# Attention slot schedule: K projection moved within and across slots on three engines, layer-norm and router-exp work split onto a late ScalarE plan

A Trainium2 kernel in raw Bass, reviewed for correctness before it was run.

## The reference

~~~python
import numpy as np
import jax
import jax.numpy as jnp
def _softmax(x, axis=-1):
    return jax.nn.softmax(x, axis=axis)
def _gelu(x):
    return jax.nn.gelu(x, approximate=True)
def _silu(x):
    return jax.nn.silu(x)
def _sigmoid(x):
    return jax.nn.sigmoid(x)
def _layernorm(x, axis=-1, eps=1e-05):
    m = jnp.mean(x, axis=axis, keepdims=True)
    v = jnp.var(x, axis=axis, keepdims=True)
    return (x - m) / jnp.sqrt(v + eps)
def _scatter_add(tgt, idx, src, axis=0):
    return tgt.at[idx].add(src)
def _segment_sum(src, seg, n):
    return jax.ops.segment_sum(src, seg, n)
kernel_name = 'mk_sandwich_d1_jaxref_r8_27681c'
def setup_inputs(seed: int=0):
    np.random.seed(seed)
    _w = jnp.asarray
    def _L0_attn_setup():
        import jax, jax.numpy as jnp
        import numpy as np
        BLOCK = 32
        NUM_HEADS = 16
        HEAD_DIM = 128
        FP4_GRID = jnp.array([0.0, 0.5, 1.0, 1.5, 2.0, 3.0, 4.0, 6.0], dtype=jnp.float32)
        def quantize_to_mxfp4(w, block_size=BLOCK):
            D, F = w.shape
            blocks = w.reshape(D // block_size, block_size, F)
            amax = jnp.max(jnp.abs(blocks), axis=1)
            e = jnp.floor(jnp.log2(jnp.maximum(amax, 1e-12) / 6.0))
            scale = jnp.exp2(e)
            v = blocks / scale[:, None, :]
            idx = jnp.argmin(jnp.abs(jnp.abs(v)[..., None] - FP4_GRID), axis=-1)
            codes = jnp.sign(v) * FP4_GRID[idx]
            return (codes.reshape(D, F).astype(jnp.float32), scale.astype(jnp.float32))
        def _mxfp4_matmul(x, codes, scales, block_size=BLOCK):
            w = codes * jnp.repeat(scales, block_size, axis=0)
            return x @ w
        key = jax.random.key(seed)
        ks = jax.random.split(key, 9)
        B, S, D = (2, 256, 256)
        feat = NUM_HEADS * HEAD_DIM
        x = jax.random.normal(ks[0], (B, S, D), dtype=jnp.float32)
        def make_w(k, din, dout):
            w = jax.random.normal(k, (din, dout), dtype=jnp.float32) * (1.0 / np.sqrt(din))
            return quantize_to_mxfp4(w, BLOCK)
        wq_codes, wq_scales = make_w(ks[1], D, feat)
        wk_codes, wk_scales = make_w(ks[2], D, feat)
        wv_codes, wv_scales = make_w(ks[3], D, feat)
        wo_codes, wo_scales = make_w(ks[4], feat, D)
        bq = jnp.zeros((feat,), jnp.float32)
        bk = jnp.zeros((feat,), jnp.float32)
        bv = jnp.zeros((feat,), jnp.float32)
        bo = jnp.zeros((D,), jnp.float32)
        return {'x': x, 'wq_codes': wq_codes, 'wq_scales': wq_scales, 'bq': bq, 'wk_codes': wk_codes, 'wk_scales': wk_scales, 'bk': bk, 'wv_codes': wv_codes, 'wv_scales': wv_scales, 'bv': bv, 'wo_codes': wo_codes, 'wo_scales': wo_scales, 'bo': bo}
    _L0_attn_in = _L0_attn_setup()
    def _L0_ffn_setup():
        import jax, jax.numpy as jnp
        import numpy as np
        TOP_K = 6
        N_GROUP = 8
        TOPK_GROUP = 3
        CAPACITY = 96
        RSF = 1.0
        key = jax.random.key(seed)
        ks = jax.random.split(key, 8)
        B, S, H = (1, 512, 256)
        E, M = (64, 176)
        MS = 352
        sc = 0.02
        return {'hidden_states': jax.random.normal(ks[0], (B, S, H), jnp.float32), 'gate_weight': jax.random.normal(ks[1], (E, H), jnp.float32) * sc, 'Wg': jax.random.normal(ks[2], (E, M, H), jnp.float32) * sc, 'Wu': jax.random.normal(ks[3], (E, M, H), jnp.float32) * sc, 'Wd': jax.random.normal(ks[4], (E, H, M), jnp.float32) * sc, 'Sg': jax.random.normal(ks[5], (MS, H), jnp.float32) * sc, 'Su': jax.random.normal(ks[6], (MS, H), jnp.float32) * sc, 'Sd': jax.random.normal(ks[7], (H, MS), jnp.float32) * sc}
    _L0_ffn_in = _L0_ffn_setup()
    _d = {'L0_attn_x': _L0_attn_in['x'], 'L0_attn_wq_codes': _L0_attn_in['wq_codes'], 'L0_attn_wq_scales': _L0_attn_in['wq_scales'], 'L0_attn_bq': _L0_attn_in['bq'], 'L0_attn_wk_codes': _L0_attn_in['wk_codes'], 'L0_attn_wk_scales': _L0_attn_in['wk_scales'], 'L0_attn_bk': _L0_attn_in['bk'], 'L0_attn_wv_codes': _L0_attn_in['wv_codes'], 'L0_attn_wv_scales': _L0_attn_in['wv_scales'], 'L0_attn_bv': _L0_attn_in['bv'], 'L0_attn_wo_codes': _L0_attn_in['wo_codes'], 'L0_attn_wo_scales': _L0_attn_in['wo_scales'], 'L0_attn_bo': _L0_attn_in['bo'], 'L0_ffn_gate_weight': _L0_ffn_in['gate_weight'], 'L0_ffn_Wg': _L0_ffn_in['Wg'], 'L0_ffn_Wu': _L0_ffn_in['Wu'], 'L0_ffn_Wd': _L0_ffn_in['Wd'], 'L0_ffn_Sg': _L0_ffn_in['Sg'], 'L0_ffn_Su': _L0_ffn_in['Su'], 'L0_ffn_Sd': _L0_ffn_in['Sd']}
    _x0 = _d['L0_attn_x']
    _d['L0_attn_x'] = jax.random.normal(jax.random.fold_in(jax.random.key(seed), 1), (16, 256, 256), dtype=_x0.dtype)
    del _x0
    return _d
def reference(L0_attn_x, L0_attn_wq_codes, L0_attn_wq_scales, L0_attn_bq, L0_attn_wk_codes, L0_attn_wk_scales, L0_attn_bk, L0_attn_wv_codes, L0_attn_wv_scales, L0_attn_bv, L0_attn_wo_codes, L0_attn_wo_scales, L0_attn_bo, L0_ffn_gate_weight, L0_ffn_Wg, L0_ffn_Wu, L0_ffn_Wd, L0_ffn_Sg, L0_ffn_Su, L0_ffn_Sd):
    def _L0_attn_ref(x, wq_codes, wq_scales, bq, wk_codes, wk_scales, bk, wv_codes, wv_scales, bv, wo_codes, wo_scales, bo):
        import jax, jax.numpy as jnp
        import numpy as np
        BLOCK = 32
        NUM_HEADS = 16
        HEAD_DIM = 128
        FP4_GRID = jnp.array([0.0, 0.5, 1.0, 1.5, 2.0, 3.0, 4.0, 6.0], dtype=jnp.float32)
        def quantize_to_mxfp4(w, block_size=BLOCK):
            D, F = w.shape
            blocks = w.reshape(D // block_size, block_size, F)
            amax = jnp.max(jnp.abs(blocks), axis=1)
            e = jnp.floor(jnp.log2(jnp.maximum(amax, 1e-12) / 6.0))
            scale = jnp.exp2(e)
            v = blocks / scale[:, None, :]
            idx = jnp.argmin(jnp.abs(jnp.abs(v)[..., None] - FP4_GRID), axis=-1)
            codes = jnp.sign(v) * FP4_GRID[idx]
            return (codes.reshape(D, F).astype(jnp.float32), scale.astype(jnp.float32))
        def _mxfp4_matmul(x, codes, scales, block_size=BLOCK):
            w = codes * jnp.repeat(scales, block_size, axis=0)
            return x @ w
        B, S, D = x.shape
        q = _mxfp4_matmul(x, wq_codes, wq_scales) + bq
        k = _mxfp4_matmul(x, wk_codes, wk_scales) + bk
        v = _mxfp4_matmul(x, wv_codes, wv_scales) + bv
        q = q.reshape(B, S, NUM_HEADS, HEAD_DIM)
        k = k.reshape(B, S, NUM_HEADS, HEAD_DIM)
        v = v.reshape(B, S, NUM_HEADS, HEAD_DIM)
        scores = jnp.einsum('bqhd,bkhd->bhqk', q, k) / jnp.sqrt(jnp.float32(HEAD_DIM))
        attn = jax.nn.softmax(scores, axis=-1)
        out = jnp.einsum('bhqk,bkhd->bqhd', attn, v).reshape(B, S, NUM_HEADS * HEAD_DIM)
        return _mxfp4_matmul(out, wo_codes, wo_scales) + bo
    def _L0_ffn_ref(hidden_states, gate_weight, Wg, Wu, Wd, Sg, Su, Sd):
        import jax, jax.numpy as jnp
        import numpy as np
        TOP_K = 6
        N_GROUP = 8
        TOPK_GROUP = 3
        CAPACITY = 96
        RSF = 1.0
        B, S, H = hidden_states.shape
        E, M, _ = Wg.shape
        K, NG, TG, C = (TOP_K, N_GROUP, TOPK_GROUP, CAPACITY)
        x = hidden_states.reshape(-1, H)
        T = x.shape[0]
        logits = x.astype(jnp.float32) @ gate_weight.astype(jnp.float32).T
        scores = jax.nn.softmax(logits, axis=-1)
        group_scores = scores.reshape(T, NG, E // NG).max(axis=-1)
        _, gidx = jax.lax.top_k(group_scores, TG)
        gmask = jnp.zeros((T, NG), scores.dtype).at[jnp.arange(T)[:, None], gidx].set(1.0)
        smask = jnp.repeat(gmask, E // NG, axis=1)
        tmp_scores = jnp.where(smask > 0, scores, 0.0)
        topk_w, topk_i = jax.lax.top_k(tmp_scores, K)
        topk_w = topk_w * RSF
        flat = topk_i.reshape(-1)
        oh = jax.nn.one_hot(flat, E, dtype=jnp.int32)
        pos = jnp.sum(jnp.cumsum(oh, axis=0) * oh, axis=-1) - 1
        slot = flat * C + jnp.minimum(pos, C - 1)
        tok = jnp.arange(T * K) // K
        buf = jnp.zeros((E * C, H), x.dtype).at[slot].set(x[tok]).reshape(E, C, H)
        g = jnp.einsum('ech,emh->ecm', buf, Wg)
        u = jnp.einsum('ech,emh->ecm', buf, Wu)
        out = jnp.einsum('ecm,ehm->ech', jax.nn.silu(g) * u, Wd).reshape(E * C, H)
        yk = out[slot].reshape(T, K, H)
        y = jnp.sum(yk * topk_w[..., None].astype(yk.dtype), axis=1)
        shared = jax.nn.silu(x @ Sg.T) * (x @ Su.T) @ Sd.T
        return (y + shared).reshape(B, S, H)
    x = L0_attn_x
    x = x + _layernorm(_L0_attn_ref(_layernorm(x, axis=-1), L0_attn_wq_codes, L0_attn_wq_scales, L0_attn_bq, L0_attn_wk_codes, L0_attn_wk_scales, L0_attn_bk, L0_attn_wv_codes, L0_attn_wv_scales, L0_attn_bv, L0_attn_wo_codes, L0_attn_wo_scales, L0_attn_bo), axis=-1)
    x = x + _layernorm(_L0_ffn_ref(_layernorm(x, axis=-1), L0_ffn_gate_weight, L0_ffn_Wg, L0_ffn_Wu, L0_ffn_Wd, L0_ffn_Sg, L0_ffn_Su, L0_ffn_Sd), axis=-1)
    return x
_drawn_inputs = setup_inputs
def setup_inputs(seed=0):
    import zlib
    import numpy as np
    out = dict(_drawn_inputs(seed))
    spreads = {'L0_attn_bq': (0.0, 0.1),
     'L0_attn_bk': (0.0, 0.1),
     'L0_attn_bv': (0.0, 0.1),
     'L0_attn_bo': (0.0, 0.1)}
    factors = {}
    for name, (base, spread) in spreads.items():
        noise = np.random.default_rng([zlib.crc32(name.encode()), seed]).standard_normal(out[name].shape)
        drawn = base * np.exp(spread * noise) if base else spread * noise
        out[name] = jnp.asarray(drawn.astype(out[name].dtype))
    for name, factor in factors.items():
        out[name] = (out[name] * factor).astype(out[name].dtype)
    return out
~~~

## The kernel before

This version passed the check below.

Parts that the change does not touch are left out, as marked.

~~~python
from contextlib import ExitStack
import concourse.bass as bass
from concourse import mybir
F32 = mybir.dt.float32
F16 = mybir.dt.float16
U32 = mybir.dt.uint32
I32 = mybir.dt.int32
ALU = mybir.AluOpType
ACT = mybir.ActivationFunctionType
AX = mybir.AxisListType.X
NP = 8
NH = 16
NI = NP * NH
NU = 2 * NI
D = 256
E = 64
CAP = 96
NST = 3
SCALE = 128.0 ** -0.5
SX, SW, SQ, SV, SP_, SO = 4.0, 4.0, 16.0, 2.0, 64.0, 128.0
SG, SA = 64.0, 64.0
EPS = 1e-5
RSQRT_MAGIC = float(0x5F3759DF)
NOSIGN = 0x7FFF7FFF
FAR = 1.0e6
ROW = D + E + 1
NRING = 6
NB = 6
class Chain:
    def __init__(self, sem, plan):
        self.sem, self.plan, self.n = sem, plan, 0
    def step(self, engine, slot, fn, waits=()):
        before = self.n
        self.n += 1
        def run(eng):
            eng.wait_ge(self.sem, before)
            for s, v in waits:
                eng.wait_ge(s, v)
            fn(eng).then_inc(self.sem, 1)
        self.plan[engine].setdefault(slot, []).append(run)
        return self.n
def build(nc, x, wc, wsc, wo_c, wo_s, bqkv, bo, gateT, sguT, sdT, ewT, ewd, out):
    ctx = ExitStack()
    with ctx:
        def sb(name, shape, dt=F32):
            return ctx.enter_context(nc.sbuf_tensor(name, shape, dt))
        def sem(name):
            return ctx.enter_context(nc.semaphore(name))
        bank = [ctx.enter_context(nc.psum_tensor(f"bank{i}", [128, 512], F32)) for i in range(8)]
        bS, bPT, bO, bACC, bP0, bP1 = bank[0:2], bank[2], bank[3], bank[4:6], bank[6], bank[7]
        Hd = nc.dram_tensor("Hd", [4096, D], F32, kind="Internal").ap()
        Xd = nc.dram_tensor("Xd", [4096, D], F32, kind="Internal").ap()
        BUF = nc.dram_tensor("BUF", [CAP * E, ROW], F32, kind="Internal").ap()
        Y = [nc.dram_tensor(f"Y{i}", [4096, D], F32, kind="Internal").ap() for i in range(2)]
        X = sb("X", [128, 4, 4, D])
        W = sb("W", [128, 4, 2, 4096], F16)
        SC_ = sb("SC_", [128, NST, 512])
        SS_ = sb("SS_", [128, NST, 512])
        XN = sb("XN", [128, 4, D])
        RB = sb("RB", [128, 8192])
        RBh = RB[:, :].bitcast(F16)
        XT = RBh[:, 0:4096].rearrange("p (b l c n) -> p b l c n", b=2, l=2, c=2)
        QK = RBh[:, 4096:8192].rearrange("p (b m l n) -> p b m l n", b=2, m=2, l=2)
        V = RBh[:, 8192:16384].rearrange("p (b l t n) -> p b l t n", b=2, l=2, t=4)
        P = sb("P", [128, 2, 512])
        PT = sb("PT", [128, 2, 2, 512], F16)
        O = sb("O", [128, 2, 2, 256], F16)
        A = sb("A", [128, 4, D])
        RT = sb("RT", [128, 2, 4, ROW])
        HT = sb("HT", [128, 2, 2, 4096], F16)
# ... lines 71 to 87 left out
        mv = sb("mv", [128, 2, 4, 2])
        nw = sb("nw", [128, 2, 4, 4])
        gm0 = sb("gm0", [128, 4])
        gm1 = sb("gm1", [128, 4])
# ... lines 92 to 103 left out
        M = sb("M", [128, 4, E], F16)
        MC = sb("MC", [128, E], F16)
        Ms = sb("Ms", [128, E])
        L = sb("L", [128, E])
# ... lines 108 to 113 left out
        KP = Sx
# ... lines 115 to 119 left out
        def take(n, dt=F32):
            a = Wf[:, at[0]:at[0] + n]
            at[0] += n
            return a if dt == F32 else a.bitcast(dt)
        sgf = take(1408).rearrange("p (m c n) -> p m c n", m=2, c=2)
        sdf = take(768).rearrange("p (j n) -> p j n", j=3)
# ... lines 126 to 132 left out
        BE = take(NB * ROW).rearrange("p (b n) -> p b n", b=NB)
        BT = take(2 * 192).rearrange("p (b n) -> p b n", b=2)
        sl2 = take(2 * 192).rearrange("p (b n) -> p b n", b=2)
        ac2 = take(2 * 192).rearrange("p (b j n) -> p b j n", b=2, j=2)
        OW = take(4 * 256).rearrange("p (b n) -> p b n", b=4)
        OUT95 = take(256)
        LB = take(ROW)
# ... lines 140 to 143 left out
        EG = RB[:, 0:NRING * 704].rearrange("p (b n) -> p b n", b=NRING)
        ED = RB[:, NRING * 704:NRING * (704 + 512)].rearrange("p (b n) -> p b n", b=NRING)
# ... lines 146 to 148 left out
        lix = sb("lix", [64, 1], U32)
        names = ("c0 cg cd gt S nm e r pn pt ph pl pv oh ol wo q qh ql k kh kl v vh vl xc po fc wm wh wl "
                 "lf lc fd hd bi yi dd lb sw swh swl sg ssl saf sah sal sdn sy et ebt eg esl eac eo eow wix wt wtc").split()
        s = {n: sem(f"s_{n}") for n in names + ["mx"]}
        s_x = [sem(f"s_x{i}") for i in range(4)]
        s_st = [sem(f"s_st{i}") for i in range(NST)]
        s_x1 = [sem(f"s_x1{i}") for i in range(2)]
        s_sc = [sem(f"s_sc{i}") for i in range(2)]
        s_ew = [sem(f"s_ew{i}") for i in range(NRING)]
        s_be = [sem(f"s_be{i}") for i in range(NB)]
        s_ya = [sem(f"s_ya{i}") for i in range(2)]
        s_o95 = [sem(f"s_o95{i}") for i in range(4)]
        s_ys = [sem(f"s_ys{i}") for i in range(2)]
        s_fl = [sem(f"s_fl{i}") for i in range(3)]
        s_fo = [sem(f"s_fo{i}") for i in range(2)]
        plan = {k: {} for k in ("pe", "act", "dve", "pool", "sp")}
        XC, PO, LC = Chain(s["xc"], plan), Chain(s["po"], plan), Chain(s["lc"], plan)
        FC = [Chain(s["fc"], plan), Chain(s["fd"], plan)]
        PRO = -1
        END = NU + 3
        def stats(ch, which, slots, src, waits=()):
            v, y, a, b = (nw[:, which, k, :] for k in range(4))
            def bn(eng):
                for t in range(4):
                    r = eng.bn_stats(st[:, which, t, :], src(t))
                return r
            def ag(eng):
                for t in range(4):
                    r = eng.bn_aggr(mv[:, which, t, :], st[:, which, t, :])
                return r
            ch.step("dve", slots[0], bn, waits)
            ch.step("dve", slots[0], ag)
            ch.step("dve", slots[1], lambda e: e.tensor_scalar(v, mv[:, which, :, 1], EPS, None, ALU.add))
            ch.step("dve", slots[1], lambda e: e.tensor_scalar(y.bitcast(I32), v.bitcast(I32), -0.5, RSQRT_MAGIC,
                                                              ALU.mult, ALU.add))
            for k in range(3):
                sl_ = slots[1 + k]
                ch.step("dve", sl_, lambda e: e.tensor_tensor(a, y, y, ALU.mult))
                ch.step("dve", sl_, lambda e: e.scalar_tensor_tensor(out=b, in0=a, scalar=-0.5, in1=v,
                                                                     op0=ALU.mult, op1=ALU.mult))
                ch.step("dve", sl_, lambda e: e.scalar_tensor_tensor(out=y, in0=b, scalar=1.5, in1=y,
                                                                     op0=ALU.add, op1=ALU.mult))
        def normal(ch, which, slot, dst, src, waits=()):
            y, b = nw[:, which, 1, :], nw[:, which, 3, :]
            ch.step("dve", slot, lambda e: e.scalar_tensor_tensor(out=b, in0=mv[:, which, :, 0], scalar=-1.0, in1=y,
                                                                 op0=ALU.mult, op1=ALU.mult))
            def f(eng):
                for t in range(4):
                    r = eng.activation(dst(t), src(t), ACT.Identity, bias=nw[:, which, 3, t:t + 1],
                                       scale=nw[:, which, 1, t:t + 1])
                return r
            return ch.step("act", slot if slot < 0 or slot >= 1000 else slot + 1, f, waits)
        p1_busy = {}
        def turn(ch, slot, src, c, dst, waits=(), wr=()):
            def pe(eng):
                for t in range(4):
                    r = eng.transpose(bP1[:, t * 128:(t + 1) * 128], src(t, c), ident[:, :])
                return r
            ch.step("pe", slot, pe, waits)
            ch.step("act", slot + 1 if slot >= 0 else slot,
                    lambda e: e.activation(dst(0), bP1[:, :], ACT.Copy, scale=SX), wr)
            n = ch.step("dve", slot + 1 if slot >= 0 else slot,
                        lambda e: e.scalar_tensor_tensor(out=dst(1), in0=bP1[:, :], scalar=SX, in1=dst(0),
                                                         op0=ALU.mult, op1=ALU.subtract))
            p1_busy[slot] = (ch.sem, n)
        def k_read(slot):
            return (s["kl"], min(NI, slot // 2 + 2))
        xt_ready = {}
        def x_jobs(bp):
            g = bp % 4
            base = (bp - 1) * 32
            def load(eng):
                if bp >= 4:
                    eng.wait_ge(s_x1[bp % 2], 16 * ((bp - 4) // 2 + 1))
                eng.dma_start(X[:, g, :, :], x[bp * 512:(bp + 1) * 512, :].rearrange("(t p) d -> p t d", p=128)
                              ).then_inc(s_x[g], 16)
            plan["sp"].setdefault(PRO if bp < 3 else base, []).append(load)
            sl_ = [PRO] * 8 if bp == 0 else [base + k for k in (2, 3, 4, 5, 6, 11, 13)]
            stats(XC, 0, sl_, lambda t: X[:, g, t, :], [(s_x[g], 16 * (bp // 4 + 1))])
# ... lines 228 to 238 left out
        def w_job(n):
# ... lines 240 to 254 left out
            cnt = 2 * (n // NST + 1)
            plan["sp"].setdefault(slot, []).append(load)
            if m < 3:
                o = c * 2048 + chn * 512
# ... lines 259 to 264 left out
            def high(eng):
                eng.wait_ge(s["wm"], n + 1)
                eng.activation(hi, SC_[:, b, :], ACT.Copy, scale=SW).then_inc(s["wh"], 1)
            def low(eng):
                eng.wait_ge(s["wh"], n + 1)
                eng.scalar_tensor_tensor(out=lo, in0=SC_[:, b, :], scalar=SW, in1=hi,
# ... lines 271 to 278 left out
            now = n < 14
            plan["pool"].setdefault(slot, []).append(scaled)
            plan["act"].setdefault(slot if now else slot + 1, []).append(high)
            plan["dve"].setdefault(slot if now else slot + 2, []).append(low)
            w_ready[wjobs[n]] = n + 1
        def flag_jobs():
            def rows(eng):
                eng.wait_ge(s["lf"], 32)
                return eng.tensor_reduce(low1, lowbits, AX, ALU.max)
            LC.step("dve", 25, rows)
            LC.step("pe", 27, lambda e: e.transpose(bP1[0:1, 0:128], low1, ident[:, :]), [k_read(27)])
            n = LC.step("dve", 28, lambda e: e.tensor_reduce(low2, bP1[0:1, 0:128], AX, ALU.max))
            p1_busy[27] = (LC.sem, n)
            return LC.step("dve", 28, lambda e: e.tensor_scalar(low3, low2, 1.0, None, ALU.min))
        ht_ready, acc_free, m_ready = {}, {}, {}
        def post_jobs(bp):
            g, base = bp % 4, (bp + 1) * 32
            rt = bp % 2
            def at_(k):
                return base + k
            for h in range(2):
                acc_free[(bp, h)] = PO.step(
# ... lines 301 to 307 left out
            for h in range(2):
                PO.step("pool", at_(9 + h), lambda e, h=h: e.tensor_tensor(
                    X[:, g, 2 * h:2 * h + 2, :], X[:, g, 2 * h:2 * h + 2, :], A[:, 2 * h:2 * h + 2, :], ALU.add))
            stats(PO, 1, [at_(k) for k in (11, 12, 12, 13)], lambda t: X[:, g, t, :])
# ... lines 312 to 315 left out
            def store(eng, n=n):
# ... lines 317 to 321 left out
                eng.dma_start(Hd[bp * 512:(bp + 1) * 512, :].rearrange("(t p) d -> p t d", p=128),
                              RT[:, rt, :, 0:D]).then_inc(s["hd"], 16)
            plan["sp"].setdefault(at_(14), []).append(store)
            for c in range(2):
                w = [k_read(at_(15 + 2 * c))]
# ... lines 327 to 329 left out
            def logits(eng):
                for t in range(4):
                    k = 0
                    for c in range(2):
                        for a, b in ((0, 0), (0, 1), (1, 0)):
                            r = eng.matmul(bP1[:, t * E:(t + 1) * E],
                                           HT[:, a, c, bp * 512 + t * 128:bp * 512 + (t + 1) * 128],
                                           gT[:, b, c, :], start=(k == 0), stop=(k == 5))
                            k += 1
                return r
            PO.step("pe", at_(21), logits, [k_read(at_(21)), (s["c0"], 4)])
            lg = bP1[:, 0:4 * E].rearrange("p (t e) -> p t e", t=4)
            PO.step("dve", at_(22), lambda e: e.tensor_reduce(gm0[:, :], lg, AX, ALU.max, negate=True))
            PO.step("dve", at_(22), lambda e: e.tensor_scalar(gm1[:, :], gm0[:, :], 1.0 / (SX * SG), None, ALU.mult))
            def gexp(eng):
                for t in range(4):
                    r = eng.activation(Sx[:, t, :], bP1[:, t * E:(t + 1) * E], ACT.Exp, bias=gm1[:, t:t + 1],
                                       scale=1.0 / (SX * SG), accum_out=gsum[:, t:t + 1])
                return r
            n = PO.step("act", at_(22), gexp)
            p1_busy[at_(21)] = (PO.sem, n)
            PO.step("dve", at_(23), lambda e: e.reciprocal(grec[:, :], gsum[:, :]))
            PO.step("dve", at_(23), lambda e: e.tensor_tensor(Sx[:, :, :], Sx[:, :, :],
                                                              grec[:, :].unsqueeze(2).broadcast_to([128, 4, E]), ALU.mult))
            PO.step("dve", at_(23), lambda e: e.tensor_reduce(
                gs[:, :, :], Sx[:, :, :].rearrange("p t (g k) -> p t g k", k=8), AX, ALU.max))
            def four(f):
                def run(eng):
                    for t in range(4):
                        r = f(eng, t)
                    return r
                return run
            PO.step("dve", at_(24), four(lambda e, t: e.max(g8[:, t, :], gs[:, t, :])))
            PO.step("dve", at_(24), four(lambda e, t: e.max_index(gi[:, t, :], g8[:, t, :], gs[:, t, :])))
            PO.step("dve", at_(24), lambda e: e.tensor_tensor(
# ... lines 365 to 382 left out
            def pos(eng):
                for t in range(4):
# ... lines 385 to 388 left out
                    r = eng.matmul(o, tri[:, :], M[:, t, :], start=False, stop=True)
                return r
            PO.step("pe", at_(29), pos, [k_read(at_(29))])
            pp = bP1[:, 0:4 * E].rearrange("p (t e) -> p t e", t=4)
            PO.step("dve", at_(30), lambda e: e.scalar_tensor_tensor(
# ... lines 394 to 407 left out
            for t in range(4):
                for k in range(6):
                    def scatter(eng, t=t, k=k, n=n):
                        eng.wait_ge(s["po"], n)
                        eng.wait_ge(s["bi"], 16 * 4)
                        eng.indirect_dma_start(BUF, bass.IndirectOffsetOnAxis(ap=ix[:, rt, t, k:k + 1], axis=0),
                                               RT[:, rt, t, :], None, bounds_check=CAP * E - 1, oob_is_err=False
                                               ).then_inc(s_sc[rt], 16)
                    plan["pool"].setdefault(at_(32 + t * 6 + k), []).append(scatter)
            PO.step("dve", at_(31), lambda e: e.tensor_reduce(
                Ms[:, :], M[:, :, :].rearrange("p t e -> p e t"), AX, ALU.add))
# ... lines 419 to 428 left out
        LOW_READY = flag_jobs()
# ... lines 430 to 433 left out
        LAST = NU + 33
        PO.step("dve", LAST, lambda e: e.memset(LB[0:E, D:D + E], 1.0), [(s["wo"], NU)])
        PO.step("dve", LAST, lambda e: e.memset(LB[0:E, D + E:ROW], FAR))
        PO.step("pe", LAST, lambda e: e.transpose(bP1[0:E, 0:128], L[:, :], ident[:, :]))
        PO.step("dve", LAST, lambda e: e.tensor_reduce(lmax[:, :], bP1[0:E, 0:128], AX, ALU.max))
        PO_END = PO.step("dve", LAST, lambda e: e.tensor_scalar(lix[:, :], lmax[:, :], -1.0, 0.0, ALU.add, ALU.max))
        fin_out = {}
        def final_jobs(g):
            b, b3, slot, ch = g % 2, g % 3, 1000 + g // 2, FC[g % 2]
            banks = (bACC[0], bACC[1]) if b == 0 else (bP0, bP1)
            def mm(eng):
                for t in range(4):
                    r = eng.matmul(banks[t // 2][:, t % 2 * 256:(t % 2 + 1) * 256],
                                   W95T[:, (4 * g + t) * 128:(4 * g + t + 1) * 128], OUT95[0:E, :],
                                   start=True, stop=True)
                return r
            def add(e, k, h):
                a = ft[:, b, 2 * h:2 * h + 2, :].rearrange("p t n -> p (t n)")
                f = fin[:, b3, k, 2 * h:2 * h + 2, :].rearrange("p t n -> p (t n)")
                return e.tensor_tensor(a, banks[h][:, :] if k == 0 else a, f, ALU.add)
            v, y, a, c = (nw[:, b, k, :] for k in range(4))
            w = [(s["wtc"], NP)] + [(s_o95[k], 16 * E // 4) for k in range(4)] if g < 2 else []
            yield ch.step("pe", slot, mm, w)
            w = [(s_fl[b3], 48 * (g // 3 + 1))] + ([(s_fo[b], 16 * (g // 2))] if g >= 2 else [])
            for h in range(2):
                yield ch.step("dve", slot, lambda e, h=h: add(e, 0, h), w)
            yield ch.step("pool", slot, lambda e: add(e, 1, 0))
            yield ch.step("dve", slot, lambda e: add(e, 1, 1))
            def bn(eng):
                for t in range(4):
                    r = eng.bn_stats(st[:, b, t, :], ft[:, b, t, :])
                return r
            def ag(eng):
                for t in range(4):
                    r = eng.bn_aggr(mv[:, b, t, :], st[:, b, t, :])
                return r
            yield ch.step("dve", slot, bn)
            yield ch.step("dve", slot, ag)
# ... lines 472 to 481 left out
            yield
            yield ch.step("pool", slot, lambda e: add(e, 2, 0))
            fin_out[g] = ch.step("dve", slot, lambda e: add(e, 2, 1))
            yield
        last_slot = max(max(v) for v in plan.values())
        for g in range(0, NP, 2):
            for _ in zip(final_jobs(g), final_jobs(g + 1)):
                pass
        def run_plan(who, eng, slot):
            for f in plan[who].get(slot, []):
                f(eng)
        SLOTS = range(0, END)
        TAIL = range(END, last_slot + 1)
        UP = {NU + 6: 0, NU + 12: 1, NU + 20: 2, NU + 26: 3, NU + 34: 4, NU + 35: 5, NU + 36: 6, NU + 37: 7}
        DN = {NU + 19: 0, NU + 24: 1, NU + 30: 2, NU + 34: 3, NU + 35: 4, NU + 36: 5, NU + 37: 6, NU + 38: 7}
        GB = ((bS[0], bS[1]), (bPT, bO))
        MT = (128, 128, 96)
        block = ctx.enter_context(nc.Block())
        @block.sync
        def _(eng):
# ... lines 502 to 505 left out
            eng.dma_start(gTf[:, :, :], gateT.rearrange("(c p) e -> p c e", p=128)).then_inc(s["gt"], 16)
            run_plan("sp", eng, PRO)
            for slot in SLOTS:
                run_plan("sp", eng, slot)
                if 24 <= slot < 32 and slot % 2 == 0:
                    n = (slot - 24) // 2
                    eng.wait_ge(s["S"], slot)
                    eng.wait_ge(s["cg"], 11)
                    eng.dma_start(BUF[n * 1536:(n + 1) * 1536, :].rearrange("(k p) c -> p k c", p=128),
                                  zrow[:, :].unsqueeze(1).broadcast_to([128, 12, ROW])).then_inc(s["bi"], 16)
                if 32 <= slot < 48 and slot % 2 == 0:
                    n = (slot - 32) // 2
                    eng.wait_ge(s["S"], slot)
# ... lines 519 to 585 left out
        def _(eng):
# ... lines 587 to 593 left out
            c(eng.affine_select(out=ident[:, :], in_=ident[:, :], compare_op=ALU.not_equal, fill=1.0, base=0,
                                pattern=[[-1, 128]], channel_multiplier=1))
            run_plan("pool", eng, PRO)
            c(eng.memset(tri[:, :], 1.0), True)
            c(eng.affine_select(out=tri[:, :], in_=tri[:, :], compare_op=ALU.is_gt, fill=0.0, base=0,
# ... lines 599 to 608 left out
            for u in SLOTS:
                w = u - 1
                if 0 <= w < NU:
                    eng.wait_ge(s["r"], w + 1)
                    p = P[:, w % 2, :].rearrange("p (t k) -> p t k", t=2)
                    eng.tensor_tensor(p, p, rr[:, w % 4, :].unsqueeze(2).broadcast_to([128, 2, 256]), ALU.mult
                                      ).then_inc(s["pn"], 1)
                run_plan("pool", eng, u)
            for slot in TAIL:
                run_plan("pool", eng, slot)
            eng.wait_ge(s["po"], PO_END)
            eng.wait_ge(s["hd"], 16 * NP)
# ... lines 621 to 633 left out
            for g in range(NP // 2):
                run_plan("pool", eng, 1000 + g)
        @block.tensor
        def _(eng):
            PASS = ((0, 0), (0, 1), (1, 0))
            def passes(w, low):
                return [p for p in PASS if low or p[w] == 0]
            def proj_qk(i, m, low):
                bp, h = i // NH, i % NH
                bk_ = bP0 if m == 0 else bP1
# ... lines 644 to 646 left out
                if m == 0:
                    if i:
                        eng.wait_ge(s["vl"], min(NI, i + 2))
                else:
                    eng.wait_ge(s["kl"], i)
                    if 2 * (i - 1) - 1 in p1_busy and i:
                        eng.wait_ge(*p1_busy[2 * (i - 1) - 1])
                k, n = 0, 2 * len(passes(0, low))
                for c in range(2):
                    for a, b in passes(0, low):
                        r = eng.matmul(bk_[:, :], W[:, m, a, c * 2048 + h * 128:c * 2048 + (h + 1) * 128],
                                       XT[:, bp % 2, b, c, :], start=(k == 0), stop=(k == n - 1))
                        k += 1
                r.then_inc(s["q" if m == 0 else "k"], 1)
            def proj_v(j, low):
                g, t = j // 4, j % 4
                bp, hg = g // 4, g % 4
                eng.wait_ge(s["xc"], xt_ready[bp])
                if bp == 0:
                    eng.wait_ge(s["wl"], w_ready[(2, hg, 1)])
                eng.wait_ge(s["ql"], 1 if j < 3 else min(NI, j - 1))
                if j < 3:
                    eng.wait_ge(s["vl"], j)
                k, n = 0, 2 * len(passes(1, low))
                for c in range(2):
                    for a, b in passes(1, low):
                        r = eng.matmul(bP0[:, :], XT[:, bp % 2, a, c, t * 128:(t + 1) * 128],
                                       W[:, 2, b, c * 2048 + hg * 512:c * 2048 + (hg + 1) * 512],
# ... lines 675 to 698 left out
            def pv(u):
# ... lines 700 to 712 left out
                r.then_inc(s["pv"], 1)
            def proj_o(u, low):
                i, q = u // 2, u % 2
                bp, h = i // NH, i % NH
                if bp == 0:
                    eng.wait_ge(s["wl"], w_ready[(3, h // 4, 1)])
                if h == 0 and bp:
                    eng.wait_ge(s["po"], acc_free[(bp - 1, q)])
                eng.wait_ge(s["ol"], u + 1)
                n = len(passes(1, low))
                for t in range(2):
                    for k, (a, b) in enumerate(passes(1, low)):
                        r = eng.matmul(bACC[q][:, t * 256:(t + 1) * 256], O[:, u % 2, a, t * 128:(t + 1) * 128],
                                       W[:, 3, b, h * 256:(h + 1) * 256], start=(h == 0 and t == 0 and k == 0),
                                       stop=(h == NH - 1 and k == n - 1), skip_group_check=True)
                r.then_inc(s["wo"], 1)
            run_plan("pe", eng, PRO)
            proj_qk(0, 0, True)
            proj_qk(0, 1, True)
            for j in range(3):
                proj_v(j, True)
            def attention(slots, low):
                for u in slots:
                    i = u // 2
                    if u < NU:
                        scores(u)
                        if u % 2 == 0 and i + 1 < NI:
                            proj_qk(i + 1, 0, low)
                            proj_qk(i + 1, 1, low)
                        if u % 2 == 1 and i + 3 < NI:
                            proj_v(i + 3, low)
                    if 0 <= u - 3 < NU:
                        proj_o(u - 3, low)
                    if 0 <= u - 1 < NU:
                        turn_p(u - 1)
                    if 0 <= u - 2 < NU:
                        pv(u - 2)
                    run_plan("pe", eng, u)
            attention(range(0, 32), True)
            eng.wait_ge(s["lc"], LOW_READY)
            low = eng.value_load(low3[0:1, 0:1], min_val=0, max_val=1)
            with eng.If(low == 0):
                attention(range(32, END), False)
            with eng.Else():
                attention(range(32, END), True)
            def shared_up(g):
                for j in range(3):
                    k = 3 * g + j
                    M_ = MT[j]
                    if k == 0:
                        eng.wait_ge(s["swl"], 3)
                        eng.wait_ge(s["e"], NU)
                    if k == 1:
# ... lines 766 to 795 left out
            for slot in TAIL:
                run_plan("pe", eng, slot)
                if slot in UP:
                    shared_up(UP[slot])
# ... lines 800 to 851 left out
            for g in range(NP // 2):
                run_plan("pe", eng, 1000 + g)
        @block.scalar
        def _(eng):
            def q_high(i, m):
                h = i % NH
                eng.wait_ge(s["q" if m == 0 else "k"], i + 1)
                if i >= 2:
                    eng.wait_ge(s["S"], 2 * i - 2)
                if i == 0:
                    eng.wait_ge(s["c0"], 2)
                eng.activation(QK[:, i % 2, m, 0, :], (bP0 if m == 0 else bP1)[:, :], ACT.Identity,
                               bias=bqk[:, m, h:h + 1]).then_inc(s["qh" if m == 0 else "kh"], 1)
            def v_high(j):
                eng.wait_ge(s["v"], j + 1)
                if j >= 8:
                    eng.wait_ge(s["pv"], 8 * (j // 4 - 1))
                eng.activation(V[:, j // 4 % 2, 0, j % 4, :], bP0[:, :], ACT.Copy, scale=SV / (SX * SW)
                               ).then_inc(s["vh"], 1)
            run_plan("act", eng, PRO)
            q_high(0, 0)
            q_high(0, 1)
            for j in range(3):
                v_high(j)
            for u in SLOTS:
                i = u // 2
                if 0 <= u - 3 < NU:
                    w = u - 3
                    h = w // 2 % NH
                    eng.wait_ge(s["pv"], w + 1)
                    if w >= 2:
                        eng.wait_ge(s["wo"], w - 1)
                    eng.activation(O[:, w % 2, 0, :], bO[:, 0:256], ACT.Identity, bias=bqk[:, 2, h:h + 1]
                                   ).then_inc(s["oh"], 1)
                run_plan("act", eng, u)
                if u < NU:
                    if u % 2 == 0 and i + 1 < NI:
                        q_high(i + 1, 0)
                        q_high(i + 1, 1)
                    if u % 2 == 1 and i + 3 < NI:
                        v_high(i + 3)
                    eng.wait_ge(s["nm"], u + 1)
                    if u >= 2:
                        eng.wait_ge(s["pt"], u - 1)
                    for t in range(2):
                        r = eng.activation(P[:, u % 2, t * 256:(t + 1) * 256], bS[u % 2][:, t * 256:(t + 1) * 256],
                                           ACT.Exp, bias=nm[:, u % 4, t:t + 1], scale=SCALE / (SQ * SQ),
                                           accum_out=rs[:, u % 4, t:t + 1])
                    r.then_inc(s["e"], 1)
                if 0 <= u - 1 < NU:
                    w = u - 1
                    eng.wait_ge(s["pt"], w + 1)
                    if w >= 2:
                        eng.wait_ge(s["pv"], w - 1)
                    eng.activation(PT[:, w % 2, 0, :], bPT[:, :], ACT.Copy, scale=SP_).then_inc(s["ph"], 1)
            eng.wait_ge(s["sw"], 16 * 4)
            eng.activation(sgh[:, 0, :, :, :], sgf, ACT.Copy, scale=SG).then_inc(s["swh"], 1)
            eng.activation(sdh[:, 0, 0:2, :], sdf[:, 0:2, :], ACT.Copy, scale=SG).then_inc(s["swh"], 1)
            eng.activation(sdh[0:96, 0, 2, :], sdf[0:96, 2, :], ACT.Copy, scale=SG).then_inc(s["swh"], 1)
            def act_up(g):
                for j in range(3):
                    k = 3 * g + j
                    eng.wait_ge(s["sg"], k + 1)
                    if k >= 2:
                        eng.wait_ge(s["saf"], k - 1)
                    eng.activation(sl[0:MT[j], k % 2, :], GB[k % 2][0][0:MT[j], :], ACT.Silu, scale=1.0 / (SX * SG)
                                   ).then_inc(s["ssl"], 1)
                    eng.wait_ge(s["saf"], k + 1)
                    if g >= 2:
                        eng.wait_ge(s["sdn"], 4 * (g - 1))
                    eng.activation(ah[0:MT[j], g % 2, 0, j, :], af[0:MT[j], k % 2, :], ACT.Copy
                                   ).then_inc(s["sah"], 1)
            def act_down(g):
                for h in range(2):
# ... lines 926 to 928 left out
                    eng.activation(yst[:, g % 2, 2 * h:2 * h + 2, :].rearrange("p t n -> p (t n)"), bACC[h][:, :],
                                   ACT.Copy, scale=1.0 / (SA * SG)).then_inc(s["sy"], 1)
            for slot in TAIL:
                run_plan("act", eng, slot)
                if slot in UP:
                    act_up(UP[slot])
# ... lines 935 to 946 left out
            def e_out(e):
# ... lines 948 to 951 left out
                eng.activation(OW[0:CAP, e % 4, :], (bPT, bO)[e % 2][0:CAP, 0:256], ACT.Copy,
                               scale=BE[0:CAP, e % NB, D + e:D + e + 1]).then_inc(s["eow"], 1)
            for e in range(E + 2):
                if 0 <= e - 1 < E:
# ... lines 956 to 958 left out
            for g in range(NP // 2):
                run_plan("act", eng, 1000 + g)
        @block.vector
        def _(eng):
            eng.wait_ge(s["cd"], 16 * 3)
            eng.tensor_scalar(bqk[:, 0:2, :], bqk[:, 0:2, :], SQ, None, ALU.mult).then_inc(s["c0"], 1)
            eng.tensor_scalar(bqk[:, 2, :], bqk[:, 2, :], SO, None, ALU.mult).then_inc(s["c0"], 1)
            run_plan("dve", eng, PRO)
            def q_low(i, m):
                h = i % NH
                eng.wait_ge(s["qh" if m == 0 else "kh"], i + 1)
# ... lines 970 to 972 left out
            def v_low(j):
                eng.wait_ge(s["vh"], j + 1)
                eng.scalar_tensor_tensor(out=V[:, j // 4 % 2, 1, j % 4, :], in0=bP0[:, :], scalar=SV / (SX * SW),
                                         in1=V[:, j // 4 % 2, 0, j % 4, :], op0=ALU.mult, op1=ALU.subtract
                                         ).then_inc(s["vl"], 1)
            q_low(0, 0)
            q_low(0, 1)
            for j in range(3):
                v_low(j)
# ... lines 982 to 986 left out
            for u in SLOTS:
# ... lines 988 to 998 left out
                if u < NU:
                    eng.wait_ge(s["S"], u + 1)
                    eng.tensor_reduce(nm0[:, u % 4, :], bS[u % 2][:, :].rearrange("p (t k) -> p t k", t=2), AX,
                                      ALU.max, negate=True).then_inc(s["mx"], 1)
                if 0 <= u - 3 < NU:
                    w = u - 3
                    h = w // 2 % NH
                    eng.wait_ge(s["oh"], w + 1)
                    eng.scalar_tensor_tensor(out=O[:, w % 2, 1, :], in0=bO[:, 0:256], scalar=bqk[:, 2, h:h + 1],
                                             in1=O[:, w % 2, 0, :], op0=ALU.add, op1=ALU.subtract
                                             ).then_inc(s["ol"], 1)
                if u < NU:
                    eng.wait_ge(s["mx"], u + 1)
                    eng.tensor_scalar(nm[:, u % 4, :], nm0[:, u % 4, :], SCALE / (SQ * SQ), None, ALU.mult
                                      ).then_inc(s["nm"], 1)
                run_plan("dve", eng, u)
                if u < NU:
                    if u % 2 == 0 and i + 1 < NI:
                        q_low(i + 1, 0)
                        q_low(i + 1, 1)
                    if u % 2 == 1 and i + 3 < NI:
                        v_low(i + 3)
            for n, (lo, f, hi) in enumerate(((sgh[:, 1, :, :, :], sgf, sgh[:, 0, :, :, :]),
                                             (sdh[:, 1, 0:2, :], sdf[:, 0:2, :], sdh[:, 0, 0:2, :]),
                                             (sdh[0:96, 1, 2, :], sdf[0:96, 2, :], sdh[0:96, 0, 2, :]))):
                eng.wait_ge(s["swh"], n + 1)
                for m in range(2 if n == 0 else 1):
                    pick = (lambda a: a[:, m, :, :]) if n == 0 else (lambda a: a)
                    r = eng.scalar_tensor_tensor(out=pick(lo), in0=pick(f), scalar=SG, in1=pick(hi),
                                                 op0=ALU.mult, op1=ALU.subtract)
                r.then_inc(s["swl"], 1)
            def dve_up(g):
                for j in range(3):
                    k = 3 * g + j
                    eng.wait_ge(s["ssl"], k + 1)
# ... lines 1034 to 1039 left out
            for slot in TAIL:
                run_plan("dve", eng, slot)
                if slot in UP:
                    dve_up(UP[slot])
# ... lines 1044 to 1062 left out
            for g in range(NP // 2):
                run_plan("dve", eng, 1000 + g)
def kernel(**inputs):
    import numpy as _np
# ... lines 1067 to 1089 left out
    args = [nc.dram_tensor(k, a.shape, _mybir.dt.from_np(a.dtype), kind="ExternalInput").ap()
            for k, a in arrays.items()]
    out = nc.dram_tensor("out_0", (4096, 256), _mybir.dt.float32, kind="ExternalOutput").ap()
    build(nc, *args, out)
    r = _run(nc, [arrays], core_ids=[0])
    return r.results[0]["out_0"].reshape(16, 256, 256)
~~~

## The change

The change takes side work off the critical path of each attention slot. The K projection is issued after the slot's `turn_p` and `pv`; its ScalarE evacuation moves to the start of the following odd slot, and its VectorE evacuation to just before `run_plan` in that slot. Layer-norm application on ScalarE is cut into two two-tile steps, which run with the router exponential in a new `act_late` plan after the slot's softmax work. Outside the attention loop the old single-step `act` path is kept.

~~~diff
--- before.py
+++ after.py
@@ -160,9 +160,9 @@
         s_o95 = [sem(f"s_o95{i}") for i in range(4)]
         s_ys = [sem(f"s_ys{i}") for i in range(2)]
         s_fl = [sem(f"s_fl{i}") for i in range(3)]
         s_fo = [sem(f"s_fo{i}") for i in range(2)]
-        plan = {k: {} for k in ("pe", "act", "dve", "pool", "sp")}
+        plan = {k: {} for k in ("pe", "act", "act_late", "dve", "pool", "sp")}
         XC, PO, LC = Chain(s["xc"], plan), Chain(s["po"], plan), Chain(s["lc"], plan)
         FC = [Chain(s["fc"], plan), Chain(s["fd"], plan)]
         PRO = -1
         END = NU + 3
@@ -191,14 +191,19 @@
         def normal(ch, which, slot, dst, src, waits=()):
             y, b = nw[:, which, 1, :], nw[:, which, 3, :]
             ch.step("dve", slot, lambda e: e.scalar_tensor_tensor(out=b, in0=mv[:, which, :, 0], scalar=-1.0, in1=y,
                                                                  op0=ALU.mult, op1=ALU.mult))
-            def f(eng):
-                for t in range(4):
-                    r = eng.activation(dst(t), src(t), ACT.Identity, bias=nw[:, which, 3, t:t + 1],
-                                       scale=nw[:, which, 1, t:t + 1])
-                return r
-            return ch.step("act", slot if slot < 0 or slot >= 1000 else slot + 1, f, waits)
+            def f(tiles):
+                def run(eng):
+                    for t in tiles:
+                        r = eng.activation(dst(t), src(t), ACT.Identity, bias=nw[:, which, 3, t:t + 1],
+                                           scale=nw[:, which, 1, t:t + 1])
+                    return r
+                return run
+            if slot < 0 or slot >= END:
+                return ch.step("act", slot, f(range(4)), waits)
+            ch.step("act_late", slot, f((0, 1)), waits)
+            return ch.step("act_late", slot + 1, f((2, 3)))
         p1_busy = {}
         def turn(ch, slot, src, c, dst, waits=(), wr=()):
             def pe(eng):
                 for t in range(4):
@@ -345,9 +350,9 @@
                 for t in range(4):
                     r = eng.activation(Sx[:, t, :], bP1[:, t * E:(t + 1) * E], ACT.Exp, bias=gm1[:, t:t + 1],
                                        scale=1.0 / (SX * SG), accum_out=gsum[:, t:t + 1])
                 return r
-            n = PO.step("act", at_(22), gexp)
+            n = PO.step("act_late" if at_(22) < END else "act", at_(22), gexp)
             p1_busy[at_(21)] = (PO.sem, n)
             PO.step("dve", at_(23), lambda e: e.reciprocal(grec[:, :], gsum[:, :]))
             PO.step("dve", at_(23), lambda e: e.tensor_tensor(Sx[:, :, :], Sx[:, :, :],
                                                               grec[:, :].unsqueeze(2).broadcast_to([128, 4, E]), ALU.mult))
@@ -737,17 +742,18 @@
                     if u < NU:
                         scores(u)
                         if u % 2 == 0 and i + 1 < NI:
                             proj_qk(i + 1, 0, low)
-                            proj_qk(i + 1, 1, low)
                         if u % 2 == 1 and i + 3 < NI:
                             proj_v(i + 3, low)
                     if 0 <= u - 3 < NU:
                         proj_o(u - 3, low)
                     if 0 <= u - 1 < NU:
                         turn_p(u - 1)
                     if 0 <= u - 2 < NU:
                         pv(u - 2)
+                    if u % 2 == 0 and i + 1 < NI:
+                        proj_qk(i + 1, 1, low)
                     run_plan("pe", eng, u)
             attention(range(0, 32), True)
             eng.wait_ge(s["lc"], LOW_READY)
             low = eng.value_load(low3[0:1, 0:1], min_val=0, max_val=1)
@@ -874,8 +880,10 @@
             for j in range(3):
                 v_high(j)
             for u in SLOTS:
                 i = u // 2
+                if u % 2 == 1 and i + 1 < NI:
+                    q_high(i + 1, 1)
                 if 0 <= u - 3 < NU:
                     w = u - 3
                     h = w // 2 % NH
                     eng.wait_ge(s["pv"], w + 1)
@@ -886,9 +894,8 @@
                 run_plan("act", eng, u)
                 if u < NU:
                     if u % 2 == 0 and i + 1 < NI:
                         q_high(i + 1, 0)
-                        q_high(i + 1, 1)
                     if u % 2 == 1 and i + 3 < NI:
                         v_high(i + 3)
                     eng.wait_ge(s["nm"], u + 1)
                     if u >= 2:
@@ -903,8 +910,9 @@
                     eng.wait_ge(s["pt"], w + 1)
                     if w >= 2:
                         eng.wait_ge(s["pv"], w - 1)
                     eng.activation(PT[:, w % 2, 0, :], bPT[:, :], ACT.Copy, scale=SP_).then_inc(s["ph"], 1)
+                run_plan("act_late", eng, u)
             eng.wait_ge(s["sw"], 16 * 4)
             eng.activation(sgh[:, 0, :, :, :], sgf, ACT.Copy, scale=SG).then_inc(s["swh"], 1)
             eng.activation(sdh[:, 0, 0:2, :], sdf[:, 0:2, :], ACT.Copy, scale=SG).then_inc(s["swh"], 1)
             eng.activation(sdh[0:96, 0, 2, :], sdf[0:96, 2, :], ACT.Copy, scale=SG).then_inc(s["swh"], 1)
@@ -1010,13 +1018,14 @@
                 if u < NU:
                     eng.wait_ge(s["mx"], u + 1)
                     eng.tensor_scalar(nm[:, u % 4, :], nm0[:, u % 4, :], SCALE / (SQ * SQ), None, ALU.mult
                                       ).then_inc(s["nm"], 1)
+                if u % 2 == 1 and i + 1 < NI:
+                    q_low(i + 1, 1)
                 run_plan("dve", eng, u)
                 if u < NU:
                     if u % 2 == 0 and i + 1 < NI:
                         q_low(i + 1, 0)
-                        q_low(i + 1, 1)
                     if u % 2 == 1 and i + 3 < NI:
                         v_low(i + 3)
             for n, (lo, f, hi) in enumerate(((sgh[:, 1, :, :, :], sgf, sgh[:, 0, :, :, :]),
                                              (sdh[:, 1, 0:2, :], sdf[:, 0:2, :], sdh[:, 0, 0:2, :]),
~~~

## The check

The check is the build for the chip, then a run in the instruction-level simulator with its race detector on. The run must end, and the outputs must be finite and agree with the reference within bounds. The ways it can end:

A. it passes
B. a data race: two accesses to the same memory (SBUF, PSUM or DRAM) that nothing orders, a PSUM bank conflict among them
C. a semaphore race: a wait that different increments can meet, or an increment or clear that is not ordered with a wait and can change what the wait sees
D. deadlock or hang: instructions wait on each other for ever, whether the build finds the cycle, the simulator stops, or the run times out
E. NaN or inf turns up in an output or on the way
F. wrong values: finite, but they differ from the reference by more than the check allows
G. a read of memory that was never written or still holds another tile's data, or an access out of bounds
H. the build refuses the kernel: no space, an operand or instruction that the hardware rules do not allow, or a check of the builder such as low-precision accumulation
I. the chip stops the program with an error

## The review, before the run

**Late-plan coverage.** `run_plan("act_late", eng, u)` exists only inside `for u in SLOTS`, with END = 256 + 3 = 259. A late step filed at slot 259 or later would never run, and its chain would hang.
- `normal` sends slots `>= END` to `act`, but it also files `slot + 1`, so only a call at slot 258 would be lost.
- Pre-attention norms use at most (7-1)*32+13 = 205.
- For bp = 7, `base` is 256, so slot 258 is `at_(2)`. The accumulator is complete only at PE slot 258, and the copy and rsqrt steps come first, so neither post-attention norm can sit there. The second one follows `stats` at 11 to 13.
- `gexp` tests `at_(22) < END`: bp = 6 gives 246 (late) and bp = 7 gives 278 (`act`).
- `last_slot` takes a max over every plan. `act_late` is non-empty, and the 1000-slots are filed afterwards.

**Bank bP1.** Writers are K projections at even PE slots and chain steps at odd slots (11, 13, 15, 17, 21, 27, 29 modulo 32).
- K(i+1), at the end of slot 2i, waits for `kl >= i+1` and `p1_busy[2i-1]`.
- A visible chain write at slot 2i+1 waits for `k_read`, which is `kl >= i+2`. That is the same K(i+1), now read at the start of ACT slot 2i+1 and before `run_plan("dve", 2i+1)`.
- DVE needs S from `scores(2i+1)`, and `oh`, `e` and `ph` from ACT, before that point. All precede PE's `run_plan`, so no cycle closes.

**Router exponential, the tightest place.** Logits run at PE slot 21 and `gm1` at DVE slot 22. `gexp` now runs at the end of ACT slot 22, and K at PE slot 22 waits for it.
- ACT reaches its late plan only after `pt >= 22`, which is `turn_p(21)` in PE slot 22.
- With K left ahead of `turn_p` this would deadlock. The patch places K after `turn_p` and `pv`.
- ACT's other waits in that slot are `q` from `proj_qk(.,0)`, `nm` for 22, `pv >= 20`, `wo >= 18`, `S >= 22` and `pt >= 21`. All come from earlier PE work or from DVE before its plan.

**K counts.** PE issues K(1..127) at even slots 0..252. ACT and DVE consume 1..127 at odd slots 1..253, under `u % 2 == 1 and i + 1 < NI`. K(0) stays in the prologue. `scores(2i+2)` follows DVE slot 2i+1. For u >= 256 the moved PE condition is false.

**QK reuse.** `q_high(i+1,1)` waits for `S >= 2i`, so `scores(2i-1)` has finished with that half. `q_low` waits for `kh`. Safe.

**Chains.** The two normalization halves are consecutive chain steps, and the second's number is returned, so the store and the transposes wait for all four tiles. The omitted `waits` on the second half were met by the first. DVE writes `nw` at `slot`, ACT late reads it at `slot` and `slot+1`, and the next chain step follows. No later chain step needs an earlier place on the same engine: the pre-attention norm uses late 6 and 7 before the transpose at 11.

**Pool and SP.** Pool's add at slot 9 or 10 may wait for a late ACT step. The `pn` work which that ACT slot needs is issued before Pool's `run_plan`. The SP store only starts later.

**Weight jobs.** In slots 0 to 31, `high` stays in `act`, ahead of the late plan. `low` stays in the DVE plan. K's new DVE position before the plan needs K from the previous PE slot, so it does not block a `low` that PE is waiting for.

**Tail.** Block 7's norms run at `slot` instead of `slot+1`. The DVE producer is in the same tail slot's plan, before any `dve_up` on that slot, so the order holds.

**Buffers and numerics.** bP0, P, PT, O and bACC keep their waits. XT is still read by K before the same later transpose in PE order. Formulas and matmul order within each accumulation group do not change. No new allocation or operand shape appears.

**Least trust:** the dependency loop around `gexp`, bP1 and K at slot 22, together with the hidden norm slots. The numbers close the former. The visible neighbours bound the latter.

A 0.87, B 0.04, C 0.01, D 0.05, E 0.005, F 0.01, G 0.005, H 0.005, I 0.005

Forecast: A

## The result

The version passed the check.

## Which parts matter

Each of these was run through the same check:

- the change without its part at lines 195 to 349 (from `def f(eng):`) of the kernel before: was refused by the build ("ValueError: max() iterable argument is empty /   line 1097, in kernel: build(nc, *args, out) /   line 486, in build: last_slot = max(max(v) for v in plan.values())")
- the change without its part at lines 741 to 750 (from `proj_qk(i + 1, 1, low)`) of the kernel before: deadlocked ("DeadlockException: Deadlock detected! / simulate(): machine quiescent with 42 timeline(s) still parked — deadlock: /   core 0 I-1001: parked on DeviceAcquire { device: Engine { engine: Pool, component: WAIT_STAGE }, role: OTHER, parts: DeviceParts { mask: 65535, mode: 0 } }")

## Why

**Router exponential and bank bP1.** This is the place where the new schedule depends on itself. For block 0, `base` is 32, so logits run at PE slot 53 and `gexp` is filed at slot 54. `p1_busy[at_(21)] = (PO.sem, n)` records `gexp` under key 53. At slot 54, i is 27, and PE issues `proj_qk(28, 1, low)`, which looks up `2 * (28 - 1) - 1` = 53. K(28) therefore may not overwrite bP1 before `gexp` has read it.

On ScalarE, `run_plan("act_late", eng, u)` stands at the end of the slot. At slot 54 it comes after `eng.wait_ge(s["pt"], w + 1)` with w = 53, which needs `turn_p(53)`, and that call is in PE slot 54. In the new PE order `turn_p(u - 1)` and `pv(u - 2)` come before K, so ScalarE gets through and K follows.

The run without the PE part deadlocked. There the code order on PE is K(28), then `turn_p(53)`. PE waits at K(28) for `gexp`, and `gexp` lies on ScalarE behind the wait for `turn_p(53)`. Neither can move. The printed message names only a parked Pool timeline, so this cycle is read from the code and not from the tool.

**K evacuation.** `q_high(i + 1, 1)` and `q_low(i + 1, 1)` moved to odd slot 2i+1 on their engines, with the same bound `i + 1 < NI` as on PE. K(1) to K(127) are written at slots 0 to 252 and read at 1 to 253. The chain steps shown that write bP1 inside the loop, at a slot 2i+1, wait for `kl >= i + 2` through `k_read`. VectorE reaches `q_low` before `run_plan("dve", eng, u)`, so that count does not depend on the chain step itself.

The margin on VectorE is one slot. `gm1` is filed at `at_(22)`, slot 54. At `at_(23)` it would sit behind `q_low(28, 1)`, which needs K(28), which needs `gexp`, which needs `gm1`. That slip would close a cycle (not run).

**The split normalization.** The two halves are consecutive chain steps, and `return ch.step("act_late", slot + 1, f((2, 3)))` hands on the second number. Anything that waits for that number has all four tiles. Returning the first number would let a reader start with half the tiles written (not run).

**End of the loop.** `act_late` runs only for slots below END = 259, and the test `slot >= END` looks at the first half only. A call at slot 258 would file its second half at 259, where nothing runs it, and the chain would stop (not run). `gexp` avoids this with `at_(22) < END`: block 6 gives 246 and block 7 gives 278.

**The plan dictionary.** The other run left out the edits to `normal` and `gexp` while keeping the `act_late` key. The build refused it at `last_slot = max(max(v) for v in plan.values())`, because that plan had no entries. It shows that, with this `last_slot` line, the key cannot arrive without its users. It says nothing about whether the old placement of `normal` or `gexp` would work with the moved K projection.

**Not settled.** The calls of `normal`, the bodies of `turn_p` and most of `pv`, and part of the VectorE slot loop are left out, so their waits are not checked here line by line. No timing is shown, so whether the change is faster is open.

## On a chip

The pass shows that the run ends in the simulator with the race detector on and the outputs in bounds; no chip run or timing is shown. On trn2 two engines that meet in one PSUM bank and quadrant raise a collision error instead of stalling (the Trainium skill, "PSUM — Partial Sum Buffer"), so on a chip the moved K and `gexp` accesses to bP1 rest on the `k`, `kh`, `kl`, `p1_busy`, `k_read` and chain waits in the code.

## The review in hindsight

The forecast was right. The deciding step was placing `gexp` on ScalarE behind `pt >= 22` and then finding `turn_p(21)` ahead of K in PE's new order. The review stated, "With K left ahead of `turn_p` this would deadlock", and the run without the PE part did deadlock. It also noted that `act_late` is non-empty for the `last_slot` maximum, which is what the other run tripped over.

One flaw is real but small: "the pre-attention norm uses late 6 and 7 before the transpose at 11" is stated as fact, although the call lies in left-out lines. It is an inference from the list `(2, 3, 4, 5, 6, 11, 13)`. The review's slot 22 is also relative to a block's base and is written as if absolute; the first such slot is 54 for block 0.

## What to carry to other kernels

When work moves to a later place in one engine's stream, list every wait it now stands behind, and check that the instruction meeting each wait is not itself behind that work on another engine. Here the late exponential passed together with the later K projection: with the PE move left out, the kernel deadlocked. When a schedule gets a new named list, check the code that walks all lists as well, since an empty one stopped the build here.
